# A change to a kernel

A Trainium2 kernel in raw Bass. Each change is traced through the code before it is run; then its result is given, and at the end why.

## The inputs

From the reference program:

~~~python
kernel_name = 'mk_adaln_d2_jaxref_r8_111f4b'
~~~

The reference program's inputs, by name, type and shape:

~~~text
L0_attn_x: float32 [8, 512, 128]
L0_attn_w_qkv: float32 [128, 384]
L0_attn_b_qkv: float32 [384]
L0_attn_w_proj: float32 [128, 128]
L0_attn_b_proj: float32 [128]
L0_ffn_W1: float32 [8, 256, 128]
L0_ffn_b1: float32 [8, 256]
L0_ffn_W2: float32 [8, 128, 256]
L0_ffn_b2: float32 [8, 128]
L0_ffn_Wg: float32 [8, 128]
L0_ffn_bg: float32 [8]
L0_c: float32 [8, 128]
L0_wmod: float32 [128, 768]
L1_attn_Wq: float32 [128, 768]
L1_attn_Wk: float32 [128, 768]
L1_attn_Wv: float32 [128, 1536]
L1_attn_Wg: float32 [128, 1536]
L1_attn_Wo: float32 [1536, 128]
L1_attn_conv_q: float32 [768, 4]
L1_attn_conv_k: float32 [768, 4]
L1_attn_conv_v: float32 [1536, 4]
L1_attn_Wgk: float32 [128, 12]
L1_attn_Wb: float32 [128, 12]
L1_attn_b_b: float32 [12]
L1_attn_A_log: float32 [12]
L1_attn_dt_bias: float32 [12]
L1_attn_g_norm_weight: float32 [128]
L1_ffn_router_w: float32 [128, 8]
L1_ffn_w1: float32 [128, 512]
L1_ffn_b1: float32 [512]
L1_ffn_w2: float32 [512, 128]
L1_ffn_b2: float32 [128]
L1_c: float32 [8, 128]
L1_wmod: float32 [128, 768]
~~~

## The kernel

This version passes the check below. Parts that the changes do not touch are left out, as marked.

~~~python
from contextlib import ExitStack
import concourse.bass as bass
from concourse import mybir
F32 = mybir.dt.float32
BF16 = mybir.dt.bfloat16
U32 = mybir.dt.uint32
ALU = mybir.AluOpType
ACT = mybir.ActivationFunctionType
AX = mybir.AxisListType
P = 128
MASKED = -1.0e30
ENTER, LEAVE = (0, 3), 4
EXP_LN = "natural_log_exp_and_others"
IN_ROW = {
# ... lines 15 to 24 left out
    "bm_ready": 12, "b_out": 512, "b_in": 64, "t_ready": 4, "t_out": 128, "t_in": 1024, "x_zero": 1, "lv_ps": 64, "lv_16": 24,
# ... lines 26 to 34 left out
def adaln_two_layers(nc, L0_attn_x, L0_attn_w_qkv, L0_attn_b_qkv, L0_attn_w_proj, L0_attn_b_proj, L0_ffn_W1, L0_ffn_b1,
# ... lines 36 to 40 left out
    NT = T // P
# ... lines 42 to 47 left out
    HD, DK, DV = 12, 64, 128
# ... lines 49 to 57 left out
    NQK, NCV = 2 * NP, 2 * NP + HD
    FT = L1_ffn_w1.shape[1] // P
    BS = 16
    NBK = P // BS
    with ExitStack() as ctx:
        def sb(name, shape, dt=F32):
            return ctx.enter_context(nc.sbuf_tensor(name, shape, dt))
        def dram(name, shape, dt=F32):
            return nc.dram_tensor(name, shape, dt).ap()
# ... lines 67 to 76 left out
        mask16d = sb("mask16d", [P, DK])
        mask_q = sb("mask_q", [P, GH, P], BF16)
        mask_k = sb("mask_k", [P, GH, P], BF16)
        eye16 = sb("eye16", [NBK * HD, BS * BS])
# ... lines 81 to 87 left out
        wgate = sb("wgate", [P, HD * DV])
# ... lines 89 to 93 left out
        conv = sb("conv", [P, NCV, 4])
# ... lines 95 to 113 left out
        h_t = sb("h_t", [P, T])
        gates = sb("gates", [P, 4, D])
        st = sb("st", [P, NT, 6])
        mv = sb("mv", [P, 3, NT])
        rstd = sb("rstd", [P, NT])
        small = sb("small", [P, 512])
        vq = sb("vq", [P, NQK * T + NT * HD * DV])
        qk_t = vq[:, 0:NQK * T].rearrange("p (n t) -> p n t", t=T)
        v_all = vq[:, NQK * T:].rearrange("p (c h v) -> p c h v", c=NT, h=HD)
        half = HA * T // 2
        q_stack = vq[:, 0:half].bitcast(BF16).rearrange("p (h t) -> p h t", h=HA)
        k_stack = vq[:, half:2 * half].bitcast(BF16).rearrange("p (h t) -> p h t", h=HA)
        v32 = vq[:, 2 * half:2 * half + NT * HA * 32].rearrange("p (c h d) -> p c h d", c=NT, h=HA)
        o = 2 * half + NT * HA * 32
        y32 = vq[:, o:o + 4 * T].rearrange("p (g t) -> p g t", g=4)
        HW = HD * P
        arena = sb("arena", [P, 14 * HW])
        used = [0]
        def carve(n):
            used[0] += n
            return arena[:, used[0] - n:used[0]]
        def heads(ap, w=P):
            return ap.rearrange("p (h w) -> p h w", w=w)
        kd_a, gm_a, pt_a = carve(HW), carve(HW), carve(2 * HW)
        dec_a, bm_a, ub_a, t_a, x_a, rb_a, qse_a, dl_a, ob_a = [carve(HW) for _ in range(9)]
        ktok, sd_a = carve(HW // 2), carve(HW // 2)
        kd = kd_a.rearrange("p (i h d) -> p i h d", i=2, h=HD)
        pt = pt_a.rearrange("p (i h w) -> p i h w", i=2, h=HD)
        dt, bm, xw = heads(dec_a), heads(bm_a), heads(x_a)
        ub, tw = heads(ub_a[:, 0:HD * DK], DK), heads(t_a[:, 0:HD * DK], DK)
        h_0 = bm_a[:, 0:T]
        gm = heads(gm_a)
        rb, qse, dl, ob = heads(rb_a), heads(qse_a), heads(dl_a), heads(ob_a)
        osq, og = rb, heads(t_a)
        ogt = sb("ogt", [P, HD, P])
        sdec = sd_a.rearrange("p (n v) -> p n v", n=NP)
        ksq, qsq = dl_a[:, 0:HW // 2], dl_a[:, HW // 2:HW]
        state = sb("state", [P, NP, DV])
        t16 = sb("t16", [P, HD, DK])
        x16 = sb("x16", [P, HD, DK])
        u32 = sb("u32", [P, HD, 32])
        u64 = sb("u64", [P, HD, DK])
        bm2 = sb("bm2", [P, HD, P])
        def gate(c):
            return ogt if c + 1 < NT else bm2
        bms = [bm, bm2]
        blk = sb("blk", [NBK * HD, BS * BS])
        blk_t = sb("blk_t", [NBK * HD, BS * BS])
        blk_x = sb("blk_x", [NBK * HD, BS * BS])
        blk_tmp = small
        gk = sb("gk", [P, NT, HD])
        beta = sb("beta", [P, NT, HD])
        dec = sb("dec", [P, NT, 2, HD])
        neg_dec = sb("neg_dec", [P, NT, HD])
        dec_end = sb("dec_end", [P, NT, NP])
        ssq = sb("ssq", [P, NT, 2 * HD])
        rn = sb("rn", [P, NT, 2 * HD])
        fac = sb("fac", [P, 3, HD])
        acc = arena[:, 8 * HW:8 * HW + 4 * T].rearrange("p (i t) -> p i t", i=4)
        acc2 = ob_a.rearrange("p (i t) -> p i t", i=3)
        v_t = arena[:, 8 * HW + 4 * T:8 * HW + 8 * T].rearrange("p (i t) -> p i t", i=4)
        wconv = arena[:, 6 * HW:8 * HW]
        assert NCV * P <= 2 * HW
        w1t = arena[:, 8 * HW:8 * HW + NE * HT * P].rearrange("p (n m) -> p n m", m=P)
        w2t = arena[:, 8 * HW + NE * HT * P:8 * HW + 2 * NE * HT * P].rearrange("p (n m) -> p n m", m=P)
        o = 8 * HW + 2 * NE * HT * P
        hid = arena[:, o:o + 2 * HT * T].rearrange("p (i j t) -> p i j t", i=2, j=HT)
        o += 2 * HT * T
        moe = arena[:, o:o + T].rearrange("p (c d) -> p c d", c=NT)
        o += T
        p_t = [arena[:, a:a + 4 * 10 * P].rearrange("p (i w) -> p i w", i=4) for a in (0, 14 * HW - 4 * 10 * P)]
        qkf = sb("qkf", [P, 2, T])
        rest = sb("rest", [P, T])
        qkp = sb("qkp", [P, 2, PARTS, T], BF16)
        y_tok = arena[:, 5632:5632 + T].rearrange("p (c d) -> p c d", c=NT)
# ... lines 189 to 204 left out
        b_bounce = dram("b_bounce", [NBK, HD, BS, BS])
        t_bounce = dram("t_bounce", [2, NBK, HD, BS, BS])
# ... lines 207 to 241 left out
        b_out, b_in, t_ready, t_out, t_in = [sig(n) for n in ("b_out", "b_in", "t_ready", "t_out", "t_in")]
        x_zero, lv_ps, lv_16, lv_sb, lv_go = [sig(n) for n in ("x_zero", "lv_ps", "lv_16", "lv_sb", "lv_go")]
        ks_ps, r_ready, qs_ps, qse_ready, yd_ps, dl_ready, pd_ps, o_ready, su_ps, sd_ready, s_ready = [sig(n) for n in (
            "ks_ps", "r_ready", "qs_ps", "qse_ready", "yd_ps", "dl_ready", "pd_ps", "o_ready", "su_ps", "sd_ready", "s_ready")]
        gt_ps, gate_ready, osq_ready, ot_ready, of_ready, on_ready, og_ready, og_ps, ogt_ready, wo_ps, wo_done = [
            sig(n) for n in ("gt_ps", "gate_ready", "osq_ready", "ot_ready", "of_ready", "on_ready", "og_ready", "og_ps",
                             "ogt_ready", "wo_ps", "wo_done")]
# ... lines 249 to 300 left out
        stages = []
        for c in range(NT):
            if c:
                stages.append(("gate", c - 1))
            stages.append(("levels", c))
            if c == 0:
                stages += [("values", 1), ("scale_v", 0)]
            if c + 1 == NT:
                stages += [("enter_stats", 1), ("rms", c - 1), ("enter_norm", 1), ("enter_h", 1), ("gate", c)]
            elif c:
                stages.append(("rms", c - 1))
            if c + 1 < NT:
                stages.append(("subst", c + 1))
            if c:
                stages.append(("scale", c - 1))
            if c + 1 == NT:
                stages += [("enter_q", 1), ("enter_k", 1), ("enter_qkv", 1)]
            if c + 2 < NT:
                stages += [(name, c + 2) for name in ("keys", "queries", "key_scale", "query_scale", "mask")]
            stages.append(("scan", c))
            if c == 0:
                stages.append(("scale_v", 1))
            if c + 1 == NT:
                stages.append(("square", c))
            if c:
                stages.append(("project", c - 1))
            if c + 2 < NT:
                stages += [("gram", c + 2), ("attend", c + 2), ("scale_v", c + 2)]
        stages += [("rms", NT - 1), ("scale", NT - 1), ("project", NT - 1)]
        Z_LEAD = 3
        TOK_LAG, V_LAG = 6, 3
        LAST_V = NCV - 4
        act_stops = [NQK + 1, NQK + 5, NQK + 9, NCV]
        pe_stops = [NQK + 1, NQK + 2, NQK + 5, NQK + 9, NCV]
        tap_stops = [NQK + 4, NQK + 8, NCV]
        add_stops = [NQK + 4, NCV]
        def lots(stops):
            return [range(a, z) for a, z in zip([0] + stops, stops)]
        first = [(name, 0) for name in ("mask", "keys", "key_scale", "gram", "queries", "query_scale", "attend")]
# ... lines 340 to 351 stand in the diff
            (wproj[:, :], L0_attn_w_proj),
            (wo[:, :, :], L1_attn_Wo.rearrange("(h v) n -> v h n", h=HD)), (wgate[:, :], L1_attn_Wg),
            (w1[:, :], L1_ffn_w1), (w2[:, :, :], L1_ffn_w2.rearrange("(j p) n -> p j n", p=P)),
            (wgb[:, 0:HD], L1_attn_Wgk), (wgb[:, HD:2 * HD], L1_attn_Wb),
            (router0[:, :], L0_ffn_Wg.rearrange("e d -> d e")), (router1[:, :], L1_ffn_router_w),
            (conv[:, 0:NP, :], L1_attn_conv_q.rearrange("(n p) k -> p n k", p=P)),
            (conv[:, NP:NQK, :], L1_attn_conv_k.rearrange("(n p) k -> p n k", p=P)),
            (conv[:, NQK:NCV, :], L1_attn_conv_v.rearrange("(n p) k -> p n k", p=P)),
            (dt_bias[:, :], L1_attn_dt_bias.partition_broadcast(P)),
            (neg_a[:, :], L1_attn_A_log.partition_broadcast(P)),
            (beta_bias[:, :], L1_attn_b_b.partition_broadcast(P)),
            (gnorm[:, :], L1_attn_g_norm_weight.rearrange("(v a) -> v a", a=1)),
            (b1e[:, :].rearrange("p (e j) -> p e j", j=HT), L0_ffn_b1.rearrange("e (j p) -> p e j", p=P)),
            (b2e[:, :], L0_ffn_b2), (b1f[:, :], L1_ffn_b1.rearrange("(j p) -> p j", p=P)),
            (bproj[:, :], L0_attn_b_proj.partition_broadcast(P)), (b2f[:, :], L1_ffn_b2.partition_broadcast(P)),
            (bgate[:, :], L0_ffn_bg.partition_broadcast(P)),
        ]
        c_t = small[:, 0:2 * NB].rearrange("p (l b) -> p l b", l=2)
        w1raw = arena[:, 0:NE * HT * P].rearrange("p (n m) -> p n m", m=P)
        w2raw = arena[:, NE * HT * P:2 * NE * HT * P].rearrange("p (n m) -> p n m", m=P)
        wmod = arena[:, 2 * NE * HT * P:2 * NE * HT * P + 12 * D].rearrange("p (l j d) -> p l j d", l=2, j=6)
        g_rows = y32[0:NB, 0, :]
        g_tmp = y32[0:NB, 1, :]
        zero_src = arena[:, 5632:7424].bitcast(BF16)
        one_src = arena[0:PARTS * 8, 8192:8704].bitcast(BF16)
        const_loads += [
            (w1raw.rearrange("p (e j) d -> p e j d", j=HT), L0_ffn_W1.rearrange("e (j p) d -> p e j d", p=P)),
            (w2raw.rearrange("p (e j) m -> p e j m", j=HT), L0_ffn_W2.rearrange("e o (j m) -> o e j m", m=P)),
        ]
        first_loads = [
            (c_t[:, 0, :], L0_c.rearrange("b d -> d b")), (c_t[:, 1, :], L1_c.rearrange("b d -> d b")),
# ... lines 383 to 391 left out
        def _(pe):
# ... lines 393 to 410 left out
            def enter_norm(b, ahead):
                transpose_norm(b, ENTER[ahead])
            def enter_qkv(b, ahead):
# ... lines 414 to 440 left out
            enter_norm(0, 0)
            enter_qkv(0, 0)
# ... lines 443 to 455 left out
            with pe.Fori(0, NB) as b:
# ... lines 457 to 610 left out
                def decays():
                    pe.wait_ge(gk_ready, at(b, gk_ready, 1))
                    steps_of = gk[:, :, :].rearrange("p c h -> p (c h)")
                    for k, mask in enumerate((upto, later, ones)):
                        last = mm(dec_bank[:, k * NT * HD:(k + 1) * NT * HD], mask[:, :], steps_of, start=True, stop=True)
                    last.then_inc(small_ps, 1)
                pe.wait_ge(wc_in, at(b, wc_in, 48))
                def convolve(i):
                    tiles = lots(pe_stops)[i]
                    for n in range(tiles.start + (Z_LEAD if i else 0), min(tiles.stop + Z_LEAD, NCV)):
                        if n == Z_LEAD:
                            decays()
                        elif n == 2 * Z_LEAD:
                            mask(0)
# ... lines 625 to 633 left out
                def to_rows(c, first, done, banks):
                    for i, lot in enumerate((range(0, 4), range(4, NP))):
                        if first == 0 and c < 2:
                            pe.wait_ge(k_sq, at(b, k_sq, 2 * c + i + 1))
                        for j in lot:
                            last = tr(banks[i][:, j % 4 * P:(j % 4 + 1) * P], qk_t[:, first + j, c * P:(c + 1) * P], ident[:, :])
                        last.then_inc(done, 1)
                def keys(c):
# ... lines 642 to 653 left out
                def queries(c):
                    to_rows(c, 0, qt_ps, q_banks(c))
                def mask(c):
# ... lines 657 to 665 left out
                def key_row(g, j):
                    h = range(HD)[HS[g]][j]
                    return h, slice(DK * (h % 2), DK * (h % 2) + DK)
                def key_products(c, banks, with_first, done, ready):
                    sl = slice(c * P, (c + 1) * P)
                    for n, (g, j) in enumerate(BY_ROWS):
# ... lines 672 to 675 left out
                        h, rows = key_row(g, j)
                        last = mm(banks[g][:, j * P:(j + 1) * P], qk_t[rows, NP + h // 2, sl], qk_t[rows, with_first + h // 2, sl],
# ... lines 678 to 682 left out
                def gram(c):
# ... lines 684 to 690 left out
                def attend(c):
# ... lines 692 to 695 left out
                def levels(c):
# ... lines 697 to 707 left out
                    for s in range(8):
                        keep_warm(3, {3: 4, 4: 2, 6: 2}.get(s, 0))
                        for g in range(NL):
# ... lines 711 to 723 left out
                            for j in range(LH):
                                h = LH * g + j
                                o = j * DK
                                if s == 6:
                                    last = mm(ps[DK:P, o:o + DK], bms[c % 2][0:DK, h, DK:P], tw[0:DK, h, :], start=True, stop=True)
                                    continue
                                if s == 7:
                                    last = mm(ps[0:DK, o:o + DK], u64[DK:P, h, :], xw[DK:P, h, DK:P], start=True, stop=True)
                                    continue
                                for q in (0, DK) if s != 4 else (0,):
                                    r = slice(q, q + DK)
                                    up, low = slice(q, q + 32), slice(q + 32, q + DK)
                                    if s == 0:
                                        out_at, lhs, rhs = ps[r, o:o + DK], bms[c % 2][r, h, r], t16[r, h, :]
                                    elif s == 1:
                                        out_at, lhs, rhs = ps[r, o:o + DK], ub[r, h, :], x16[r, h, :]
                                    elif s == 2:
                                        out_at, lhs, rhs = ps[r, o:o + DK], x16[r, h, :], ub[r, h, :]
# ... lines 742 to 745 left out
                                    else:
                                        out_at, lhs, rhs = ps[up, o + 32:o + DK], u32[low, h, :], xw[low, h, low]
# ... lines 748 to 761 left out
                def scan(c):
# ... lines 763 to 771 left out
                    for name, done, banks in (("ks", ks_ps, ks_banks), ("qs", qs_ps, low_banks)):
# ... lines 773 to 778 left out
                        for n, (g, j) in enumerate(BY_ROWS):
                            if n == LOWER_FROM:
                                pe.wait_ge(lower_ps, lower())
                            h, rows = key_row(g, j)
                            lhs = qk_t[rows, (NP if name == "ks" else 0) + h // 2, sl]
                            last = mm(banks[g][:, j * P:(j + 1) * P], lhs, state[rows, h // 2, :], start=True, stop=True)
# ... lines 785 to 788 left out
                    for g in range(NG):
# ... lines 790 to 795 left out
                        for j, h in enumerate(range(HD)[HS[g]]):
                            last = mm(ps[:, j * P:(j + 1) * P], xw[:, h, :], rb[:, h, :], start=True, stop=True)
                        last.then_inc(yd_ps, 1)
                    if c + 1 < NT:
                        pe.wait_ge(kd_ready, at(b, kd_ready, c + 1))
                        for i, lot in enumerate((range(0, 4), range(4, NP))):
                            pe.wait_ge(dl_ready, at(b, dl_ready, NG * c + (2 if i == 0 else 3)))
                            ps = su_banks[i]
                            for n in lot:
                                for s in range(2):
                                    last = mm(ps[DK * s:DK * (s + 1), n % 4 * DV:(n % 4 + 1) * DV], kd[:, c % 2, 2 * n + s, :],
# ... lines 807 to 816 left out
                def project(c):
# ... lines 818 to 821 left out
                    for g in range(NG):
# ... lines 823 to 827 left out
                        for j in range(GH):
                            last = tr(ps[:, j * P:(j + 1) * P], og[:, GH * g + j, :], ident[:, :])
# ... lines 830 to 838 left out
                walk = {"conv": convolve, "values": values, "keys": keys, "queries": queries, "mask": mask, "gram": gram, "attend": attend,
                        "levels": levels, "project": project,
                        "gate": gate_proj, "scan": scan,
                        "enter_norm": lambda ahead: enter_norm(b, ahead), "enter_qkv": lambda ahead: enter_qkv(b, ahead)}
                for name, c in pe_stages:
                    if name in walk:
                        walk[name](c)
# ... lines 846 to 868 left out
        def _(dve):
# ... lines 870 to 928 left out
            def enter_stats(b, ahead):
# ... lines 930 to 933 left out
            def enter_norm(b, ahead):
                normalise(b, ENTER[ahead], xin)
            def enter_h(b, ahead):
                modulate(b, ENTER[ahead], h_0, mod_0[:, :])
            def enter_qkv(b, ahead):
# ... lines 939 to 956 left out
            enter_stats(0, 0)
            enter_norm(0, 0)
            enter_h(0, 0)
            make_gates()
            dve.wait_ge(first_in, FIRST_LOADS)
            enter_qkv(0, 0)
# ... lines 963 to 966 left out
            with dve.Fori(0, NB) as b:
# ... lines 968 to 1067 left out
                def convolve(i):
                    for n in lots(tap_stops)[i]:
                        dve.wait_ge(tap0, at(b, tap0, n + 1))
                        ps, a = z_bank(n), acc[:, n % 4, :]
                        for k in (2, 3):
                            ins = V.scalar_tensor_tensor(a[:, k:T], ps[:, 0:T - k], conv[:, n, 3 - k:4 - k], a[:, k:T], ALU.mult, ALU.add)
                            if k < 3:
                                ins.then_inc(dve_step, 1)
                                dve.wait_ge(dve_step, step())
                        ins.then_inc(taps, 1)
                def keys(c):
                    dve.wait_ge(k_sq, at(b, k_sq, 2 * c + 2))
                    V.reduce_sum(ssq[:, c, HD:2 * HD], ksq.rearrange("p (h d) -> p h d", d=DK), AX.X).then_inc(k_ss, 1)
                def queries(c):
                    dve.wait_ge(q_sq, at(b, q_sq, 2 * c + 2))
                    V.reduce_sum(ssq[:, c, 0:HD], qsq.rearrange("p (h d) -> p h d", d=DK), AX.X).then_inc(q_ss, 1)
                def key_scale(c):
                    if c == 0:
                        dve.wait_ge(dec_ready, at(b, dec_ready, 1))
                        V.tensor_scalar(neg_dec[:, :, :], dec[:, :, 0, :], -1.0, None, ALU.mult)
                    dve.wait_ge(k_norm, at(b, k_norm, c + 1))
                    V.tensor_tensor(beta[:, c, :], beta[:, c, :], ssq[:, c, HD:2 * HD], ALU.mult).then_inc(beta_ready, 1)
                def gram(c):
                    for g, hs in enumerate(HS):
                        dve.wait_ge(g_ps, at(b, g_ps, NG * c + g + 1))
                        if g != 1:
                            dve.wait_ge(dt_ready, at(b, dt_ready, NG * c + BEFORE[g]))
                        if c >= 2 and g == 0:
                            dve.wait_ge(lv_ps, at(b, lv_ps, L_PS * (c - 2) + 7 * NL))
                            dve.wait_ge(b_out, at(b, b_out, 16 * NBK * (c - 1)))
                        V.tensor_tensor(bms[c % 2][:, hs, :], g_banks(c)[g][:, :].rearrange("p (h t) -> p h t", h=GH), dt[:, hs, :], ALU.mult).then_inc(gd_ready, 1)
                def attend(c):
# ... lines 1100 to 1120 stand in the diff
                        for g in range(NL):
                            hs = slice(LH * g, LH * (g + 1))
                            dve.wait_ge(lv_ps, at(b, lv_ps, L_PS * c + NL * s + g + 1))
                            ps = level_bank(s, g)[:, 0:LH * DK].rearrange("p (h t) -> p h t", h=LH)
                            if s == 0:
                                if c == 0 and g == 0:
                                    dve.wait_ge(z_ps, at(b, z_ps, NCV))
                                ins = V.tensor_tensor(ub[:, hs, :], ps, mask16d[:, :].unsqueeze(1).to_broadcast([P, LH, DK]), ALU.mult)
                            elif s == 1:
                                if c == 0 and g == 0:
                                    dve.wait_ge(qkv_t, at(b, qkv_t, NCV))
                                if c and g == 0:
                                    dve.wait_ge(yd_ps, at(b, yd_ps, NG * c))
                                V.tensor_tensor(xw[0:DK, hs, 0:DK], x16[0:DK, hs, :], ps[0:DK], ALU.subtract)
                                ins = V.tensor_tensor(xw[DK:P, hs, DK:P], x16[DK:P, hs, :], ps[DK:P], ALU.subtract)
# ... lines 1136 to 1142 stand in the diff
                        ps = ks_banks[g]
# ... lines 1144 to 1149 stand in the diff
                            dve.wait_ge(su_ps, at(b, su_ps, 2 * c + i + 1))
                            if i == 0:
                                dve.wait_ge(qs_ps, at(b, qs_ps, NG * (c + 1)))
                            ns = slice(4 * i, min(4 * i + 4, NP))
                            n = ns.stop - ns.start
                            V.tensor_tensor(state[:, ns, :], su_banks[i][:, 0:n * DV].rearrange("p (n v) -> p n v", n=n), sdec[:, ns, :], ALU.add).then_inc(s_ready, 1)
                    for g, hs in enumerate(HS):
                        dve.wait_ge(pd_ps, at(b, pd_ps, NG * c + g + 1))
                        dve.wait_ge(qse_ready, at(b, qse_ready, NG * c + g + 1))
                        if c and g == 0:
                            dve.wait_ge(og_ready, at(b, og_ready, c))
                        V.tensor_tensor(ob[:, hs, :], low_banks[g][:, :].rearrange("p (h t) -> p h t", h=GH), qse[:, hs, :], ALU.add).then_inc(o_ready, 1)
                def rms(c):
                    dve.wait_ge(osq_ready, at(b, osq_ready, c + 1))
                    V.reduce_sum(fac[:, 0, :], osq, AX.X).then_inc(dve_step, 1)
                    dve.wait_ge(dve_step, step())
                    query_factor(c)
                def query_factor(c):
                    dve.wait_ge(q_norm, at(b, q_norm, c + 1))
                    V.tensor_scalar(fac[:, 1, :], rn[:, c, 0:HD], DK ** -0.5, None, ALU.mult).then_inc(dve_step, 1)
                    dve.wait_ge(dve_step, step())
                    V.tensor_tensor(fac[:, 2, :], fac[:, 1, :], fac[:, 1, :], ALU.mult).then_inc(dve_step, 1)
                    dve.wait_ge(dve_step, step())
                    V.tensor_tensor(fac[:, 0, :], fac[:, 0, :], fac[:, 2, :], ALU.mult).then_inc(ot_ready, 1)
                def square(c):
                    for g, hs in enumerate(HS):
                        dve.wait_ge(osq_ready, at(b, osq_ready, c + g + 1))
                        last = V.reduce_sum(fac[:, 0, hs], osq[:, hs, :], AX.X)
                    last.then_inc(dve_step, 1)
                    dve.wait_ge(dve_step, step())
                    query_factor(c)
                def scale(c):
                    dve.wait_ge(of_ready, at(b, of_ready, c + 1))
                    V.tensor_tensor(fac[:, 1, :], fac[:, 1, :], fac[:, 2, :], ALU.mult).then_inc(dve_step, 1)
                    dve.wait_ge(dve_step, step())
                    if c + 1 < NT:
                        V.tensor_tensor(ob, ob, wide(fac[:, 1, :], [P, HD, DV]), ALU.mult).then_inc(on_ready, 1)
                    else:
                        for g in range(NG):
                            dve.wait_ge(og_ready, at(b, og_ready, c + g + 1))
                            hs = slice(GH * g, GH * (g + 1))
                            V.tensor_tensor(og[:, hs, :], og[:, hs, :], wide(fac[:, 1, hs], [P, GH, DV]), ALU.mult).then_inc(on_ready, 1)
                def project(c):
                    if c + 1 == NT:
                        row_max(b, 1, 0)
                        row_max(b, 1, 1)
                    dve.wait_ge(wo_ps, at(b, wo_ps, c + 1))
                    V.tensor_tensor(wide_x(c), wo_bank(c)[:, 0:D], gates[:, 2, :], ALU.mult).then_inc(dve_step, 1)
                    dve.wait_ge(dve_step, step())
# ... lines 1199 to 1205 stand in the diff
                    walk[stage.__name__] = lambda ahead, stage=stage: stage(b, ahead)
                for name, c in dve_stages:
                    if name in walk and (name, c) != ("rms", NT - 1):
                        walk[name](c)
                dve.wait_ge(wo_done, at(b, wo_done, NT))
                layer_norm(LEAVE, xs)
                top = small[:, 32:64].rearrange("p (c e) -> p c e", c=NT)
                ex = small[:, 64:96].rearrange("p (c e) -> p c e", c=NT)
                tot, r1 = small[:, 96:100], small[:, 100:104]
                p2 = small[:, 104:112].rearrange("p (c i) -> p c i", c=NT)
                row_max(b, 1, 2)
                row_max(b, 1, 3)
                dve.wait_ge(rt_ps, at(b, rt_ps, 1))
                logits = rt_bank[:, 0:NT * NE].rearrange("p (c e) -> p c e", c=NT)
                V.reduce_max(tot, logits, AX.X).then_inc(dve_step, 1)
                dve.wait_ge(dve_step, step())
                V.tensor_tensor(ex, logits, wide(tot, [P, NT, NE]), ALU.subtract).then_inc(rt_d, 1)
                dve.wait_ge(rt_e, at(b, rt_e, 1))
                V.reduce_sum(tot, ex, AX.X)
                for t in range(NT):
                    last = V.max(top[:, t, :], ex[:, t, :])
                last.then_inc(dve_step, 1)
                dve.wait_ge(dve_step, step())
                V.reciprocal(r1, tot).then_inc(dve_step, 1)
                dve.wait_ge(dve_step, step())
                V.tensor_tensor(p2, top[:, :, 0:2], wide(r1, [P, NT, 2]), ALU.mult).then_inc(dve_step, 1)
                dve.wait_ge(dve_step, step())
                V.tensor_tensor(tot, p2[:, :, 0], p2[:, :, 1], ALU.add).then_inc(dve_step, 1)
                dve.wait_ge(dve_step, step())
                V.reciprocal(r1, tot).then_inc(dve_step, 1)
# ... lines 1236 to 1257 left out
        def _(act):
            A = nc.scalar
            act.wait_ge(spare_made, 1)
            def flat(rows):
                return rows.rearrange("r h t -> (r h t)")
# ... lines 1263 to 1274 left out
            def deviation(b, k):
                act.wait_ge(ln_var, at(b, ln_var, k + 1))
                A.activation(lnv[:, :], mv[:, 1, :], ACT.Ln, scale=1.0 / D, bias=eps5[:, 0:1]).then_inc(act_step, 1)
                act.wait_ge(act_step, step())
                A.activation(rstd[:, :], lnv[:, :], ACT.Exp, scale=-0.5).then_inc(ln_rstd, 1)
            def enter_stats(b, ahead):
                deviation(b, ENTER[ahead])
            def enter_qkv(b, ahead):
# ... lines 1283 to 1286 left out
            enter_stats(0, 0)
            enter_qkv(0, 0)
# ... lines 1289 to 1293 left out
            with act.Fori(0, NB) as b:
# ... lines 1295 to 1305 left out
                for h in range(HA):
# ... lines 1307 to 1309 left out
                    for i, n in enumerate((T, T - P, T - 2 * P + P)):
                        act.wait_ge(st_ps, at(b, st_ps, 3 * h + i + 1))
                        A.activation(p_t[h // 4 % 2][:, h % 4, c0:c0 + n], score_t_bank(h, i)[:, 0:n], ACT.Exp, scale=SA).then_inc(p_ready, 1)
# ... lines 1313 to 1334 left out
                A.activation(zb, zb, ACT.Exp, scale=-1.0)
# ... lines 1336 to 1338 left out
                def first_tap(n):
# ... lines 1340 to 1342 left out
                    A.activation(acc[:, n % 4, :], z_bank(n)[:, :], ACT.Identity, scale=conv[:, n, 3:4])
                    A.activation(acc2[:, n % 3, 0:T - 1], z_bank(n)[:, 0:T - 1], ACT.Identity, scale=conv[:, n, 2:3]).then_inc(tap0, 1)
# ... lines 1345 to 1353 left out
                def decays():
# ... lines 1355 to 1358 left out
                    A.activation(dec_end[0:DK, :, :], sums[0:DK, 2, :, 0::2], ACT.Exp)
                    A.activation(dec_end[DK:P, :, :], sums[DK:P, 2, :, 1::2], ACT.Exp).then_inc(dec_ready, 1)
                def convolve(i):
# ... lines 1362 to 1376 left out
                def keys(c):
# ... lines 1378 to 1384 left out
                def queries(c):
# ... lines 1386 to 1388 left out
                def key_scale(c):
# ... lines 1390 to 1392 left out
                    A.activation(rn[:, c, HD:2 * HD], ssq[:, c, HD:2 * HD], ACT.Exp, scale=0.5).then_inc(act_step, 1)
                    act.wait_ge(act_step, step())
                    A.activation(ssq[:, c, HD:2 * HD], ssq[:, c, HD:2 * HD], ACT.Exp, scale=-1.0).then_inc(k_norm, 1)
                def query_scale(c):
# ... lines 1397 to 1399 left out
                    A.activation(rn[:, c, 0:HD], ssq[:, c, 0:HD], ACT.Exp, scale=-0.5).then_inc(q_norm, 1)
                def mask(c):
# ... lines 1402 to 1406 left out
                def levels(c):
                    lower = [(slice(32, 64), slice(0, 32)), (slice(96, P), slice(64, 96))]
                    for s in range(3, 8):
                        for g in range(NL):
                            hs = slice(LH * g, LH * (g + 1))
                            act.wait_ge(lv_ps, at(b, lv_ps, L_PS * c + NL * s + g + 1))
                            ps = level_bank(s, g)[:, 0:LH * DK].rearrange("p (h t) -> p h t", h=LH)
                            if s == 3:
                                for r, q in lower:
                                    ins = A.copy(u32[r, hs, :], ps[r, :, 0:32])
                            elif s == 4:
                                r, q = lower[0]
                                ins = A.mul(tw[r, hs, q], ps[r, :, q], -1.0)
                            elif s == 5:
                                for r, q in lower:
                                    ins = A.mul(xw[q, hs, r], ps[q, :, 32:DK], -1.0)
                            elif s == 6:
                                ins = A.copy(u64[DK:P, hs, :], ps[DK:P])
                            else:
                                ins = A.mul(xw[0:DK, hs, DK:P], ps[0:DK], -1.0)
                            ins.then_inc(lv_sb, 1)
                def gate_silu(c):
                    nc.scalar.preload_act_table_set("silu_and_others")
                    for g in range(NG):
                        act.wait_ge(gt_ps, at(b, gt_ps, NG * c + g + 1))
                        A.activation(gate(c)[:, GH * g:GH * (g + 1), :].rearrange("p h v -> p (h v)"), gate_banks(c)[g][:, :], ACT.Silu).then_inc(gate_ready, 1)
                    nc.scalar.preload_act_table_set(EXP_LN)
                def scan(c):
                    for g in range(NG):
                        act.wait_ge(qs_ps, at(b, qs_ps, NG * c + g + 1))
                        ps = low_banks[g]
# ... lines 1438 to 1443 stand in the diff
                        for j, h in enumerate(range(HD)[HS[g]]):
                            ins = A.mul(dl[:, h, :], ps[:, j * P:(j + 1) * P], beta[:, c, h:h + 1])
                        ins.then_inc(dl_ready, 1)
                def square(c):
                    for g, hs in enumerate(HS):
                        act.wait_ge(o_ready, at(b, o_ready, NG * c + g + 1))
                        A.activation(osq[:, hs, :], ob[:, hs, :], ACT.Square).then_inc(osq_ready, 1)
                def rms(c):
                    act.wait_ge(ot_ready, at(b, ot_ready, c + 1))
                    A.activation(fac[:, 0, :], fac[:, 0, :], ACT.Ln, scale=1.0 / DV, bias=eps5[:, 0:1]).then_inc(act_step, 1)
                    act.wait_ge(act_step, step())
                    A.activation(fac[:, 2, :], fac[:, 0, :], ACT.Exp, scale=-0.5).then_inc(of_ready, 1)
                def project(c):
                    act.wait_ge(o_ready, at(b, o_ready, NG * (c + 1)))
                    for g in range(NG):
                        act.wait_ge(og_ps, at(b, og_ps, NG * c + g + 1))
                        A.copy(ogt[:, GH * g:GH * (g + 1), :], og_banks[g][:, :].rearrange("p (h t) -> p h t", h=GH)).then_inc(ogt_ready, 1)
                walk = {"conv": convolve, "values": values, "keys": keys, "queries": queries, "key_scale": key_scale, "query_scale": query_scale,
                        "mask": mask, "levels": levels, "gate": gate_silu, "scan": scan, "square": square, "rms": rms, "project": project,
                        "enter_stats": lambda ahead: enter_stats(b, ahead), "enter_qkv": lambda ahead: enter_qkv(b, ahead)}
                for name, c in act_stages:
                    if name in walk:
                        walk[name](c)
                layer_norm(LEAVE)
                act.wait_ge(rt_d, at(b, rt_d, 1))
                A.activation(small[:, 64:96], small[:, 64:96], ACT.Exp).then_inc(rt_e, 1)
                for j in range(FT):
                    act.wait_ge(f_ps, at(b, f_ps, j + 1))
                    A.activation(hid1[:, j, :], f_bank(j)[:, :], ACT.Gelu_apprx_tanh, bias=b1f[:, j:j + 1]).then_inc(f_sb, 1)
                act.wait_ge(x_done, at(b, x_done, 2))
# ... lines 1474 to 1476 left out
        def _(pool):
# ... lines 1478 to 1500 left out
            G.memset(eye16[:, 0:BS * BS:BS + 1], 1.0)
# ... lines 1502 to 1510 left out
            G.tensor_copy(mask16d[0:DK, :], mask16[0:DK, 0:DK])
            G.tensor_copy(mask16d[DK:P, :], mask16[DK:P, DK:P]).then_inc(masks_made, 1)
# ... lines 1513 to 1531 left out
            def enter_qkv(b, ahead):
# ... lines 1533 to 1540 left out
            enter_qkv(0, 0)
            pool.wait_ge(consts_in, CONSTS)
            with pool.Fori(0, NB) as b:
# ... lines 1544 to 1549 left out
                def convolve(i):
# ... lines 1551 to 1553 left out
                def mask(c):
# ... lines 1555 to 1559 left out
                def gram(c):
# ... lines 1561 to 1569 left out
                    G.tensor_tensor(kd[:, c % 2, :, :], ktok.rearrange("p (h d) -> p h d", d=DK), wide(dec[:, c, 1, :], [P, HD, DK]), ALU.mult).then_inc(kd_ready, 1)
                def scan(c):
                    if c + 1 < NT:
                        pool.wait_ge(s_ready, at(b, s_ready, 2 * c + 1))
                        G.tensor_tensor(sdec, state[:, :, :], wide(dec_end[:, c, :], [P, NP, DV]), ALU.mult).then_inc(sd_ready, 1)
                def levels(c):
                    if c == 0:
                        pool.wait_ge(qkv_t, at(b, qkv_t, NCV))
                        pool.wait_ge(gm_ready, at(b, gm_ready, 3))
                        zero = v_pad[DK:P, 1:2].unsqueeze(1).to_broadcast([P - DK, HD, DK])
                        G.tensor_tensor(xw[DK:P, :, 0:DK], zero, zero, ALU.mult).then_inc(x_zero, 1)
                def scale_v(c):
# ... lines 1582 to 1585 left out
                    G.tensor_tensor(v_all[:, c, :, :], v_all[:, c, :, :], wide(rn[:, c, HD:2 * HD], [P, HD, DV]), ALU.mult).then_inc(v_scaled, 1)
                def rms(c):
                    pool.wait_ge(yd_ps, at(b, yd_ps, NG * (c + 1)))
                    pool.wait_ge(o_ready, at(b, o_ready, NG * (c + 1)))
                    G.tensor_tensor(osq, ob, ob, ALU.mult).then_inc(osq_ready, 1)
                def scale(c):
                    if c + 1 < NT:
                        pool.wait_ge(on_ready, at(b, on_ready, c + 1))
                        pool.wait_ge(gate_ready, at(b, gate_ready, NG * (c + 1)))
                        G.tensor_tensor(og, ob, gate(c)[:, :, :], ALU.mult).then_inc(og_ready, 1)
                    else:
                        for g in range(NG):
# ... lines 1598 to 1602 left out
                            G.tensor_tensor(og[:, hs, :], ob[:, hs, :], gate(c)[:, hs, :], ALU.mult).then_inc(og_ready, 1)
                walk = {"conv": convolve, "mask": mask, "gram": gram, "levels": levels, "scale_v": scale_v, "scan": scan, "rms": rms, "scale": scale,
                        "enter_qkv": lambda ahead: enter_qkv(b, ahead), "enter_q": lambda ahead: enter_q(b, ahead),
                        "enter_k": lambda ahead: enter_k(b, ahead)}
                for name, c in pool_stages:
                    if name in walk and (name, c) != ("rms", NT - 1):
                        walk[name](c)
        @block.sync
        def _(sp):
# ... lines 1612 to 1614 left out
            def enter_parts(b, ahead):
                of_q = stack_rows[0][0:KS].rearrange("(n r d) h t -> n r h d t", n=PARTS, r=PARTS)
                of_k = stack_rows[1][0:KS].rearrange("(r n d) h t -> n r h d t", n=PARTS, r=PARTS)
                for i, rows in enumerate((of_q, of_k)):
                    for n in range(PARTS):
                        sp.wait_ge(qk_parts, at(b, qk_parts, PARTS * i + n + 1, ahead))
                        for r in range(PARTS):
                            sp.dma_start(rows[n, r], qkp[:, i, n, :]).then_inc(parts_out[i], 16)
# ... lines 1623 to 1649 left out
            with sp.Fori(0, NB) as b:
# ... lines 1651 to 1657 left out
                nq, nv = HD * DK, HD * DV
# ... lines 1659 to 1663 left out
                for c in range(NT):
                    sp.wait_ge(bm_ready, at(b, bm_ready, NG * (c + 1)))
                    for q in range(NBK):
                        r = slice(BS * q, BS * (q + 1))
# ... lines 1668 to 1670 left out
                    sp.wait_ge(t_ready, at(b, t_ready, c + 1))
                    sp.dma_start(t_bounce[0].rearrange("q h i k -> (q h) (i k)"), blk_t[:, :]).then_inc(t_out, 16)
                    sp.dma_start(t_bounce[1].rearrange("q h i k -> (q h) (i k)"), blk_x[:, :]).then_inc(t_out, 16)
                    sp.wait_ge(t_out, at(b, t_out, 32 * (c + 1)))
                    for q in range(NBK):
                        r, d = slice(BS * q, BS * (q + 1)), slice(BS * q % DK, BS * q % DK + BS)
# ... lines 1677 to 1687 left out
def kernel(**inputs):
# ... lines 1689 to 1694 left out
    for name in _INS:
        a = _np.ascontiguousarray(inputs[name])
        arrays[f"in_{name}_dram"] = a
        args.append(nc.dram_tensor(f"in_{name}_dram", a.shape, _mybir.dt.from_np(a.dtype), kind="ExternalInput").ap())
    shape, dtype = _OUT
    args.append(nc.dram_tensor("out_dram", shape, _mybir.dt.from_np(_np.dtype(dtype)), kind="ExternalOutput").ap())
# ... lines 1701 to 1703 left out
~~~

## The check

Each version is built for the chip and then run in the instruction-level simulator with its race detector on. The run must end, and the outputs must be finite and agree with the reference within bounds. A version can fail by a data race, a semaphore race, a deadlock, NaN or inf, wrong values, a read of memory that it has not written, or a refusal by the build. The simulator fills memory that was never written with NaN and refuses most reads of bytes that still belong to an earlier tile.

## Change 1, to the kernel above

~~~diff
--- before.py
+++ after.py
@@ -340,12 +340,42 @@
         second = [(name, 1) for name in ("keys", "queries", "key_scale", "query_scale", "mask")]
         pe_stages = ([("conv", 0)] + first[1:4] + [("conv", 1)] + first[4:] + [("conv", 2)] + second
                      + [("conv", 3), ("values", 0), ("gram", 1), ("attend", 1), ("conv", 4)] + stages)
-        act_stages = [("conv", 0)] + first + [("conv", 1)] + second + [("conv", 2), ("conv", 3)] + stages
-        dve_stages = [("conv", 0)] + first + [("conv", 1)] + second[:2] + [("subst", 0)] + second[2:] + [("conv", 2), ("gram", 1), ("attend", 1)] + stages
+        act_stages = [("conv", 0)] + first + [("conv", 1)] + second + [("conv", 2), ("conv", 3)]
+        act_stages += [(name, c) for name, c in stages if name != "rms" or c + 2 >= NT]
+        SPLIT = 12
+        dve_stages = [("conv", 0)] + first + [("conv", 1)] + second[:2] + [("subst_low", 0), ("subst_high", 0)] + second[2:]
+        dve_stages += [("conv", 2), ("gram", 1), ("attend", 1)]
+        for c in range(NT):
+            dve_stages.append(("levels", c))
+            if c + 1 < NT:
+                dve_stages.append(("subst_low", c + 1))
+            else:
+                dve_stages += [("enter_stats", 1), ("rms", c - 1), ("enter_norm", 1), ("enter_h", 1), ("scale", c - 1), ("enter_qkv", 1)]
+            if c + 2 < NT:
+                dve_stages += [("keys", c + 2), ("queries", c + 2)]
+            dve_stages.append(("scan_rows", c))
+            if c + 2 < NT:
+                dve_stages.append(("key_scale", c + 2))
+            if c and c + 1 < NT:
+                dve_stages.append(("rms", c - 1))
+            if c + 1 < NT:
+                dve_stages.append(("subst_high", c + 1))
+            if c and c + 1 < NT:
+                dve_stages.append(("scale", c - 1))
+            dve_stages.append(("scan", c))
+            if c + 1 == NT:
+                dve_stages.append(("square", c))
+            if c:
+                dve_stages.append(("project", c - 1))
+            if c + 2 < NT:
+                dve_stages += [("gram", c + 2), ("attend", c + 2)]
+        dve_stages += [("scale", NT - 1), ("project", NT - 1)]
         pool_stages = [("mask", 0), ("conv", 0), ("gram", 0), ("mask", 1), ("conv", 1), ("gram", 1), ("mask", 2)]
         for name, c in stages:
-            if name != "mask":
+            if name != "mask" and (name != "scale" or c + 2 >= NT):
                 pool_stages.append((name, c))
+            if name == "scan" and 0 < c < NT - 1:
+                pool_stages.append(("scale", c - 1))
             if name == "gram" and c + 1 < NT:
                 pool_stages.append(("mask", c + 1))
         const_loads = [
@@ -1100,21 +1130,25 @@
                     for g, hs in enumerate(HS):
                         dve.wait_ge(qk2_ps, at(b, qk2_ps, NG * c + g + 1))
                         V.tensor_tensor(pt[:, c % 2, hs, :], qk2_banks(c)[g][:, :].rearrange("p (h t) -> p h t", h=GH), dt[:, hs, :], ALU.mult).then_inc(pt_ready, 1)
-                def subst(c):
+                def subst_low(c):
                     dve.wait_ge(b_in, at(b, b_in, 16 * (c + 1)))
                     if c:
                         dve.wait_ge(t_out, at(b, t_out, 32 * c))
                     V.tensor_copy(blk_t[:, :], eye16[:, :]).then_inc(dve_step, 1)
                     dve.wait_ge(dve_step, step())
+                    subst_rows(range(1, SPLIT))
+                def subst_high(c):
+                    subst_rows(range(SPLIT, BS))
+                    V.tensor_copy(blk_x[:, :].rearrange("p (c k) -> p c k", k=BS), blk_t[:, :].rearrange("p (k c) -> p c k", c=BS)).then_inc(t_ready, 1)
+                def subst_rows(rows):
                     cols = blk_t[:, :].rearrange("p (k c) -> p c k", c=BS)
                     a = blk[:, :].rearrange("p (k i) -> p i k", i=BS)
-                    for i in range(1, BS):
+                    for i in rows:
                         tmp = blk_tmp[0:NBK * HD, 0:i * i].rearrange("p (c k) -> p c k", k=i)
                         V.tensor_tensor(tmp, cols[:, 0:i, 0:i], a[:, i, 0:i].unsqueeze(1).to_broadcast([NBK * HD, i, i]), ALU.mult).then_inc(dve_step, 1)
                         dve.wait_ge(dve_step, step())
                         V.tensor_reduce(blk_t[:, i * BS:i * BS + i], tmp, AX.X, ALU.add, negate=True).then_inc(dve_step, 1)
                         dve.wait_ge(dve_step, step())
-                    V.tensor_copy(blk_x[:, :].rearrange("p (c k) -> p c k", k=BS), cols).then_inc(t_ready, 1)
                 def levels(c):
                     dve.wait_ge(t_in, at(b, t_in, 16 * 16 * (c + 1)))
                     for s in range(3):
@@ -1136,7 +1170,7 @@
                             else:
                                 ins = V.tensor_tensor(tw[:, hs, :], t16[:, hs, :], ps, ALU.subtract)
                             ins.then_inc(lv_16, 1)
-                def scan(c):
+                def scan_rows(c):
                     dve.wait_ge(v_scaled, at(b, v_scaled, c + 1))
                     for g in range(NG):
                         dve.wait_ge(ks_ps, at(b, ks_ps, NG * c + g + 1))
@@ -1144,6 +1178,7 @@
                         for j, h in enumerate(range(HD)[HS[g]]):
                             ins = V.scalar_tensor_tensor(rb[:, h, :], ps[:, j * P:(j + 1) * P], neg_dec[:, c, h:h + 1], v_all[:, c, h, :], ALU.mult, ALU.add)
                         ins.then_inc(r_ready, 1)
+                def scan(c):
                     if c + 1 < NT:
                         dve.wait_ge(sd_ready, at(b, sd_ready, c + 1))
                         for i in range(2):
@@ -1199,7 +1234,7 @@
                     V.tensor_tensor(xs[:, c, :], xs[:, c, :], wide_x(c), ALU.add).then_inc(wo_done, 1)
                 def wide_x(c):
                     return xn[:, c, :]
-                walk = {"conv": convolve, "keys": keys, "queries": queries, "key_scale": key_scale, "gram": gram, "attend": attend, "subst": subst, "levels": levels, "scan": scan, "rms": rms, "scale": scale,
+                walk = {"conv": convolve, "keys": keys, "queries": queries, "key_scale": key_scale, "gram": gram, "attend": attend, "subst_low": subst_low, "subst_high": subst_high, "levels": levels, "scan_rows": scan_rows, "scan": scan, "rms": rms, "scale": scale,
                         "project": project}
                 walk["square"] = square
                 for stage in (enter_stats, enter_norm, enter_h, enter_qkv):
@@ -1438,6 +1473,8 @@
                         for j, h in enumerate(range(HD)[HS[g]]):
                             ins = A.mul(qse[:, h, :], ps[:, j * P:(j + 1) * P], dec[:, c, 0, h:h + 1])
                         ins.then_inc(qse_ready, 1)
+                    if c and c + 1 < NT:
+                        rms(c - 1)
                     for g in range(NG):
                         act.wait_ge(yd_ps, at(b, yd_ps, NG * c + g + 1))
                         ps = high_banks[g]
~~~

### Trace

1. The diff in order.
 - `act_stages` drops `rms` for c + 2 < NT.
 - `dve_stages` is rebuilt: `subst` is split at `SPLIT = 12`, `scan` is split into `scan_rows` and `scan`, and `rms`, `key_scale` and `scale` change place. This touches `blk_t`, `blk_tmp`, `rb`, `osq`, `fac` and `ob`.
 - `pool_stages` moves `scale(c-1)` to just after `scan(c)` for 0 < c < NT-1.
 - `subst_low`, `subst_high` and `subst_rows` replace `subst`.
 - `scan_rows` takes the `rb` writes; `scan` keeps the `state` and `ob` writes.
 - `walk` gets the new names.
 - ACT `scan` calls `rms(c - 1)` between the `qse` and `dl` loops.

2. NT. `NT = T // P`, with T = 512 and P = 128, so NT = 4. ACT keeps staged `rms` for 2 and 3; `scan(1)` and `scan(2)` call `rms(0)` and `rms(1)`. All four occur once, in order, so `act_step` and `of_ready` keep their counts. `rms` is defined after `scan` in the same body, before the walk runs, so the name resolves.

3. DVE stage list by hand.
 - c=0: levels 0, subst_low 1, keys 2, queries 2, scan_rows 0, key_scale 2, subst_high 1, scan 0, gram 2, attend 2.
 - c=1: levels 1, subst_low 2, keys 3, queries 3, scan_rows 1, key_scale 3, rms 0, subst_high 2, scale 0, scan 1, project 0, gram 3, attend 3.
 - c=2: levels 2, subst_low 3, scan_rows 2, rms 1, subst_high 3, scale 1, scan 2, project 1.
 - c=3: levels 3, enter_stats, rms 2, enter_norm, enter_h, scale 2, enter_qkv, scan_rows 3, scan 3, square 3, project 2, then scale 3 and project 3.

 Dropping `rms(3)` loses nothing, since the loop skipped it anyway.

4. The split substitution. Rows 1 to 11 run in low, 12 to 15 in high: fifteen in all. Does `blk_t` survive between them? Only the substitution writes it in the printed lines, and DMA reads of it start after `t_ready`, which follows row 15. `blk_tmp` is `small`, with up to 15·15 = 225 columns on 96 partitions, and each row writes it before reading it. For c=0 the low and high stages adjoin. The final copy follows a `dve_step` wait. This closes.

5. Does the ACT call make a cycle? `scan(1)` on ACT finishes `qse` and then waits `ot_ready` ≥ 1. DVE `rms(0)` gives that after `scan_rows(1)`, which waits `ks_ps` and `v_scaled` ≥ 2. Pool `scale_v(1)` precedes Pool `rms(0)`. Then DVE `scale(0)` waits `of_ready` ≥ 1, which ACT gives before its `yd_ps` wait. No printed line makes DVE `rms(0)` wait for ACT's `dl`, so there is no cycle here.

6. Pool order for c=1: levels 1, rms 0, scan 1, scale 0, gram 3, scale_v 3. `scan(1)` waits `s_ready` ≥ 3, and `scale(0)` waits `on_ready` ≥ 1 from DVE `scale(0)`, which stands before DVE `scan(1)`. DVE `scan(1)` waits `sd_ready` ≥ 2 and `og_ready` ≥ 1. Pool gives `sd_ready` first, then `og_ready`. No cycle among these.

7. The moved `rb` writes. What lies in those bytes? The kernel says `rb, qse, dl, ob = heads(rb_a), ...` and `osq, og = rb, heads(t_a)`. So `osq` is `rb`: all 12 heads by 128 columns are the same bytes. Pool `rms(c)` does `G.tensor_tensor(osq, ob, ob, ALU.mult).then_inc(osq_ready, 1)`. DVE `rms(c)` does `dve.wait_ge(osq_ready, at(b, osq_ready, c + 1))` and then `V.reduce_sum(fac[:, 0, :], osq, AX.X)`. In the old list DVE `rms(c-1)` stood before `scan(c)`, so both the Pool write and the DVE read of the squares were over before `rb` was refilled.

8. Trip c=1 in the new order. DVE `scan_rows(1)` waits `v_scaled` ≥ 2 and `ks_ps` ≥ NG + g + 1, then writes `rb[:, h, :]` for each head. DVE's `osq_ready` ≥ 1 wait now comes later, in `rms(0)`. Does another wait order the Pool square before it?
 - `v_scaled` = 2 comes from `scale_v(1)`, posted in stage c=0, before Pool `rms(0)`.
 - Beyond VectorE's own `dve_step`, levels 1 and subst_low 2 wait on `lv_ps`, `yd_ps`, `t_in`, `b_in` and `t_out`, which come from PE and sync DMAs.
 - keys 3 and queries 3 wait on `k_sq` and `q_sq`, not on Pool's square.
 - `ks_ps` comes from PE; some lines before its first matmul (763 to 771 and 773 to 778) are left out, so a wait there cannot be excluded by print.

 On the Pool side, `rms(0)` waits `yd_ps` ≥ NG and `o_ready` ≥ NG, both about chunk 0. Neither holds Pool back until chunk 1's `rb` is consumed. The two writes are thus unordered by every printed line.

9. What each order gives. If Pool squares first, DVE overwrites `osq` with chunk 1's rows, and `rms(0)` then sums `rb` entries instead of squares. If DVE writes first, Pool overwrites the rows that PE reads as `rb[:, h, :]` in the `yd` matmul. The PE read waits, as far as is printed, for DVE's increment rather than Pool's square. No schedule is right, so even a hidden ordering wait in PE would leave wrong sums.

10. Trip c=2 repeats this: `scan_rows(2)` writes `rb` before `rms(1)` reads it, and `v_scaled` ≥ 3 was posted by `scale_v(2)` in stage c=0. Trip c=3 is free of it: rms 2 stands before scan_rows 3, so its `osq_ready` wait still orders the bytes. Trip c=0 has no earlier square in the same pass of `Fori`.

11. Operands: no new engine, dtype or access pattern appears; the Trainium skill's VectorE page puts no rule in the way of these SBUF shapes. The clash of steps 7 and 8 is between Pool and VectorE, and the Trainium skill's overview says engines are ordered only through semaphores.

12. Weighing. The substitution split, the ACT call and the Pool move close. The certain fault is the alias `osq = rb`: refilling for chunk 1 precedes the reduction of chunk 0's squares. The values are wrong on every order, but the first observable fault should be the Pool write and the VectorE write (or the PE read) of `rb_a`, which no printed wait orders. With the race detector on, a data race is the expected first report; wrong values would follow if a left-out PE wait happened to order them.

Verdict before the run: it fails with a data race (chance of passing: 4 in 100).

### Result

The version failed with a data race.

~~~text
RaceCondition: Single-core race (core 0)
WRITE(arena) without proper synchronization with prior op WRITE(arena) which is Pool instruction #91, but this WRITE is only synchronized with Pool instructions through #89.
Prior Instruction I-6049 :  PL TensorTensor wait:S[o_ready]>=R[Pool_tmp_5932] out=[dt.float32@arena_set+13824:[[21504, 128], [1, 1536]]] in=[dt.float32@arena_set+18432:[[21504, 128], [1, 1536]], dt.float32@arena_set+18432:[[21504, 128], [1, 1536]]] op=AluOpType.mult  update:S[osq_ready]++1
Current Instruction I-3919 : DVE TensorScalarPtr wait:S[ks_ps]>=R[DVE_tmp_3524] out=[dt.float32@arena_set+13824:[[21504, 128], [1, 128]]] in=[dt.float32@bank_set+2560:[[4096, 128], [1, 128]], dt.float32@neg_dec_set+12:[[48, 128], [1, 1]], dt.float32@vq_set+7680:[[12288, 128], [1, 128]]] op0=AluOpType.mult reverse0=False op1=AluOpType.add reverse1=False apply_transpose=False is_tensor_scalar_addr=False is_scalar_tensor_tensor=True is_tensor_tensor_scan=False negate_second_output=False 
~~~

## Trying a fix

Steps 7 and 8 found it: DVE I-3919 writes `rb` at `arena` 13824, `neg_dec` 12 marking chunk 1, head 0. Pool I-6049, instruction #91, writes the aliased `osq`; DVE is synchronized only through Pool #89. Step 10's chunk 2 needs the same cure.

~~~diff
--- before.py
+++ after.py
@@ -354,9 +354,9 @@
             if c + 2 < NT:
                 dve_stages += [("keys", c + 2), ("queries", c + 2)]
+            if c and c + 1 < NT:
+                dve_stages.append(("rms", c - 1))
             dve_stages.append(("scan_rows", c))
             if c + 2 < NT:
                 dve_stages.append(("key_scale", c + 2))
-            if c and c + 1 < NT:
-                dve_stages.append(("rms", c - 1))
             if c + 1 < NT:
                 dve_stages.append(("subst_high", c + 1))
~~~

`rms(c - 1)` now waits for `osq_ready` and finishes its reduction, behind a `dve_step` wait, before `scan_rows(c)` refills `rb`. Pool's square needs only chunk c - 1's `yd_ps` and `o_ready`, so no new cycle appears. Counts stay. The main risk is a second fault behind the first, such as the later ACT `rms` or Pool `scale` removing an ordering that a left-out line relied on; the printed waits argue against it. Chance of passing: 87 in 100.

The patched version passed the check.

The pass confirms that, with `rms(c - 1)` first, the refill of `rb` is ordered behind Pool's square for chunks 1 and 2, and that the rest of change 1 holds as patched in the simulator; the patched version was not run on a chip. This cures the fault. It takes back one part of change 1: `scan_rows(c)` no longer starts ahead of `rms(c - 1)`. Chunk 3 already had that order.

## Why change 1 failed

The rule is the Trainium skill's overview: engines are ordered only through semaphores, so accesses of two engines to the same bytes under two names, at least one of them a write, need some wait that orders them. Before the change, DVE `rms(c - 1)` waited on `osq_ready` ahead of `scan(c)`, and that protected the refill.

A chip is exposed too: if Pool squares first, `reduce_sum` sums chunk 1's rows (not run).

The trace in hindsight. Steps 7 and 8 decided it.

Step 9 is false in "No schedule is right", and step 12 repeats it as "The values are wrong on every order". If Pool squares only after PE has read chunk 1's `rb`, `ob` still holds chunk 0, because DVE `scan(1)` comes after `rms(0)`; the sums are then right. No printed wait forbids that order.

Step 8 left open whether a PE wait in unprinted lines orders the square. The message settles that none does. In the patched version the refill follows the reduction on DVE, so the wrong sums are gone too.

To carry over. When a stage that refills a buffer is moved ahead of a stage that waits for another engine, look for a second name on the same bytes (here `osq` is `rb`) and check that the other engine's write and the read of what it wrote still come, by waits or explicit drains, before the refill or after the last use of the refilled bytes.
